# A change to a kernel

A Trainium2 kernel in raw Bass. Each change is traced through the code before it is run; then its result is given, and at the end why.

## The inputs

From the reference program:

~~~python
kernel_name = 'mk_prb_d4_jaxref_r8_578ae8'
~~~

The reference program's inputs, by name, type and shape:

~~~text
L0_attn_x: float32 [8, 512, 128]
L0_attn_Wq: float32 [128, 128]
L0_attn_bq: float32 [128]
L0_attn_Wk: float32 [128, 128]
L0_attn_bk: float32 [128]
L0_attn_Wv: float32 [128, 128]
L0_attn_bv: float32 [128]
L0_attn_temperature: float32 [16, 1, 1]
L0_ffn_w_gate: int32 [384, 128]
L0_ffn_w_up: int32 [384, 128]
L0_ffn_w_down: int32 [128, 384]
L1_attn_Wq: float32 [128, 128]
L1_attn_bq: float32 [128]
L1_attn_Wk: float32 [128, 128]
L1_attn_bk: float32 [128]
L1_attn_Wv: float32 [128, 128]
L1_attn_bv: float32 [128]
L1_attn_Wo: float32 [128, 128]
L1_attn_bo: float32 [128]
L1_ffn_r1_w: float32 [64, 134]
L1_ffn_r1_b: float32 [64]
L1_ffn_r2_w: float32 [32, 64]
L1_ffn_w_up: float32 [32, 512, 128]
L1_ffn_w_down: float32 [32, 128, 256]
L1_ffn_a_up: float32 [16, 256, 128]
L1_ffn_a_down: float32 [16, 128, 128]
L2_attn_Wq: float32 [128, 128]
L2_attn_Wk: float32 [128, 128]
L2_attn_Wv: float32 [128, 128]
L2_attn_Wm1: float32 [32, 128]
L2_attn_bm1: float32 [32]
L2_attn_Wm2: float32 [16, 32]
L2_attn_bm2: float32 [16]
L2_attn_Wproj: float32 [128, 128]
L2_attn_Wfc: float32 [512, 128]
L2_attn_Wcp: float32 [128, 512]
L2_ffn_w_g: float32 [8, 128]
L2_ffn_c_fc: float32 [8, 128, 512]
L2_ffn_c_proj: float32 [8, 512, 128]
L3_attn_Wq: float32 [128, 128]
L3_attn_Wk: float32 [128, 128]
L3_attn_Wv: float32 [128, 128]
L3_attn_Wb: float32 [128, 4]
L3_attn_conv_q_w: float32 [128, 4]
L3_attn_conv_k_w: float32 [128, 4]
L3_attn_conv_v_w: float32 [128, 4]
L3_attn_ms_w3: float32 [128, 3]
L3_attn_ms_w15: float32 [128, 15]
L3_attn_ms_w31: float32 [128, 31]
L3_attn_kernel_mix_w: float32 [96, 32]
L3_attn_channel_mixer_w: float32 [128, 128]
L3_attn_fusion_w1: float32 [140, 256]
L3_attn_fusion_b1: float32 [256]
L3_attn_fusion_w2: float32 [256, 12]
L3_attn_fusion_b2: float32 [12]
L3_attn_o_norm_w: float32 [32]
L3_attn_Wo: float32 [128, 128]
L3_ffn_v_first: float32 [4, 256, 128]
L3_ffn_capital_shares: float32 [3]
L3_ffn_ln1_w: float32 [128]
L3_ffn_ln1_b: float32 [128]
L3_ffn_ln2_w: float32 [128]
L3_ffn_ln2_b: float32 [128]
L3_ffn_Wr: float32 [128, 128]
L3_ffn_Wv: float32 [128, 128]
L3_ffn_Wo: float32 [128, 128]
L3_ffn_Ws: float32 [128, 128]
L3_ffn_K_rwkv: float32 [2, 128, 512]
L3_ffn_V_rwkv: float32 [2, 512, 128]
L3_ffn_conf_rwkv: float32 [2, 128]
L3_ffn_W1: float32 [128, 128]
L3_ffn_W2: float32 [128, 128]
L3_ffn_W3: float32 [128, 128]
L3_ffn_conf_trans: float32 [128]
L3_ffn_w_diff: float32 [128]
L3_ffn_W_aff: float32 [128, 3]
L3_ffn_W_bridge: float32 [128, 128]
~~~

## The kernel

This version passes the check below. Parts that the changes do not touch are left out, as marked.

~~~python
import itertools
from contextlib import ExitStack
import numpy as np
import concourse.bass as bass
from concourse import mybir
F32 = mybir.dt.float32
I32 = mybir.dt.int32
U32 = mybir.dt.uint32
BF16 = mybir.dt.bfloat16
F16 = mybir.dt.float16
ALU = mybir.AluOpType
ACT = mybir.ActivationFunctionType
# ... lines 13 to 125 left out
def attention0(nc, g, w, ahead):
    ctx = ExitStack()
    with ctx:
# ... lines 129 to 143 left out
        with c1:
# ... lines 145 to 153 left out
            with nc.Block() as block:
# ... lines 155 to 201 left out
                def _(a):
                    def first(b):
# ... lines 204 to 206 left out
                    first(0)
                    for b in range(FIRST):
# ... lines 209 to 214 left out
                        if b + 1 < FIRST:
                            first(b + 1)
# ... lines 217 to 239 left out
        def batches(body):
# ... lines 241 to 248 left out
        with nc.Block() as block:
# ... lines 250 to 278 left out
            def _(v):
# ... lines 280 to 328 left out
                batches(body)
# ... lines 330 to 332 left out
            def _(a):
# ... lines 334 to 347 left out
                batches(body)
            @block.tensor
            def _(pe):
# ... lines 351 to 414 left out
                batches(body)
# ... lines 416 to 607 left out
def attend1(nc, g, A, P, batches, move, ahead, Y, got, weight):
# ... lines 609 to 615 left out
    opens, ends = batches.start == 0, batches.stop == NB
    m_first, m_last = 2 * batches.start, 2 * batches.stop - 1
    ctx = ExitStack()
    with ctx:
        k = Core(nc, ctx)
        NE = 8
        tag = f"a1_{batches.start}"
# ... lines 623 to 635 left out
        for n in range(LEAD):
            next_slot("first", *divmod(n, NU))
            if n == NU - 1:
                next_slot("turn", -1)
        for m in range(NMH):
            for u in range(NU):
                if later(m, u)[0] < NMH:
                    next_slot("first", *later(m, u))
# ... lines 644 to 656 left out
        with nc.Block() as block:
            @block.sync
            def _(sp):
# ... lines 660 to 671 left out
                for b in batches:
# ... lines 673 to 685 left out
                    if b == batches.start:
# ... lines 687 to 689 left out
            def _(pool):
# ... lines 691 to 751 left out
                for b in batches:
# ... lines 753 to 756 left out
            def _(v):
                def row_max(m, u):
                    n = slot_of["first", m, u]
# ... lines 760 to 822 left out
                for b in batches:
# ... lines 824 to 831 left out
            def _(a):
# ... lines 833 to 850 left out
                for b in batches:
# ... lines 852 to 856 left out
            def _(pe):
# ... lines 858 to 862 left out
                def first_scores(m, u):
                    i, r, q = unit(u)
                    n, s, hf = slot_of["first", m, u], m // 2 % 2, m % 2
# ... lines 866 to 884 left out
                def outputs(m, hf, n, first):
# ... lines 886 to 889 left out
                    if n == 0:
                        pe.wait_ge(S["v_ready"], m + 1)
                        if not first:
# ... lines 893 to 908 left out
                def turn(m):
# ... lines 910 to 916 left out
                    if m + 1 < NMH:
                        pe.wait_ge(S["slot_read"], slot_of["first", m + 1, NU - 1] + 1)
# ... lines 919 to 955 left out
                for b in batches:
# ... lines 957 to 1042 left out
        NT = NB * R
# ... lines 1044 to 1366 left out
def expert_weights1(nc, g, k, w):
# ... lines 1368 to 1381 left out
    def first(sp):
# ... lines 1383 to 1391 left out
    E["load_up"], E["load_down"], E["load_adapter"], E["first"] = load_up, load_down, load_adapter, first
# ... lines 1393 to 1510 left out
def layer1(nc, g, w):
    ctx = ExitStack()
    with ctx:
# ... lines 1514 to 1549 left out
        with ExitStack() as until_second:
            E = expert_weights1(nc, g, Core(nc, until_second), w)
            def expert_ahead(sp, n):
                if n == 0:
                    E["first"](sp)
# ... lines 1555 to 1574 left out
GATED_EARLY = 4
def route2(nc, g, w, tops, idx_put, idx_get, mix):
    NE, CAP = 8, int(1.25 * NTOK * 2 / 8)
    NT = NB * R
    KE = 2 * NE
    ctx = ExitStack()
    with ctx:
# ... lines 1582 to 1633 left out
        with c3:
# ... lines 1635 to 1648 left out
            with nc.Block() as block:
# ... lines 1650 to 1654 left out
                def _(v):
# ... lines 1656 to 1658 left out
                    v.wait_ge(S["loaded"], 32)
                    v.wait_ge(S["off_ready"], 1)
                    v.tensor_copy(off[:], ps_c[:])
                    v.drain()
                    v.tensor_scalar(pre[:], pre[:], off[:], None, ALU.add)
                    v.drain()
                    v.scalar_tensor_tensor(valid[:], pre[:], CAP + 0.5, flat, ALU.is_lt, ALU.mult)
                    v.drain()
                    v.scalar_tensor_tensor(flat, pre[:], base[:], valid[:], ALU.add, ALU.mult).then_inc(S["D_ready"], 1)
                    for b in range(GATED_EARLY):
                        v.wait_ge(S["taken"], 5 * b + 5)
                        v.tensor_tensor(mix["gk"][:, b], mix["gk"][:, b], mix["k"][:, b], ALU.mult)
                    v.wait_ge(S["D_turned"], 1)
                    for n in range(2):
                        v.tensor_reduce(slot[n][:], ps_d[:, :, n * NE:(n + 1) * NE], AX.X, ALU.add)
                        v.drain()
                        slot_numbers(v, slot[n][:], tops[n][:], idx_put[n][:], idx_get[n][:], q[:])
                @block.scalar
                def _(a):
                    def hidden(b):
                        a.wait_ge(S["hid_done"], b + 1)
                        a.activation(hid[:, b % 2], ps_h[b % 2][:], ACT.Relu, bias=mix["bm1"][:]).then_inc(S["hid_ready"], 1)
                    hidden(0)
                    for b in range(NB):
                        if b + 1 < NB:
                            hidden(b + 1)
                        for n, name in enumerate(("v", "q", "k", "gk", "keep")):
                            i = 5 * b + n
                            a.wait_ge(S["made"], i + 1)
                            out, src = mix[name][:, b], ps_x[i % 4][:]
                            if name == "gk":
                                m = a.activation(out, src, ACT.Sigmoid, bias=mix["bm2"][:, 0:1])
                            elif name == "keep":
                                m = a.activation(out, src, ACT.Sigmoid, scale=-1.0, bias=mix["nbm2"][:])
                            else:
                                m = a.copy(out, src)
                            m.then_inc(S["taken"], 1)
                @block.tensor
                def _(pe):
                    def hidden(b):
                        if b >= 2:
                            pe.wait_ge(S["hid_ready"], b - 1)
                        pe.matmul(ps_h[b % 2][:], mix["Wm1"][:], g.XT[:, b], start=True, stop=True).then_inc(S["hid_done"], 1)
                    def sources(b):
                        if b + 1 < NB:
                            hidden(b + 1)
                        x = g.XT[:, b]
                        for n in range(5):
                            i = 5 * b + n
                            if i >= 4:
                                pe.wait_ge(S["taken"], i - 3)
                            if n < 3:
                                m = pe.matmul(ps_x[i % 4][:], mix["W"][:, (1, 2, 0)[n]], x, start=True, stop=True)
                            else:
                                if n == 3:
                                    pe.wait_ge(S["hid_ready"], b + 1)
                                m = pe.matmul(ps_x[i % 4][:], mix["Wm2"][:, n - 3], hid[:, b % 2], start=True, stop=True)
                            m.then_inc(S["made"], 1)
                    hidden(0)
                    sources(0)
                    sources(1)
                    pe.wait_ge(S["loaded"], 32)
                    pe.wait_ge(S["total_ready"], 1)
                    pe.matmul(ps_c[:], after[:], total[:], start=True, stop=True).then_inc(S["off_ready"], 1)
                    sources(2)
                    sources(3)
                    pe.wait_ge(S["D_ready"], 1)
                    for t in range(NT):
                        m = pe.transpose(ps_d[:, t], HT[:].rearrange("e b (p r) -> e b r p", r=R)[:, t // R, t % R],
                                      g.ident[0:KE, 0:KE])
                    m.then_inc(S["D_turned"], 1)
                    for b in range(4, NB):
                        sources(b)
def experts_and_scan2(nc, g, w, mix, yT, first, bufs, weights_at, put, ahead, stored):
    NE, CAP = 8, int(1.25 * NTOK * 2 / 8)
    TS = 256
    TE = CAP // TS
    TILES = NE * TE
    NF = 4
    ORDER = (0, 2, 4, 6, 1, 3, 5, 7)
# ... lines 1739 to 1745 stand in the diff
    with ctx:
        k = Core(nc, ctx)
        selI, selJ, pick = mix["selI"], mix["selJ"], mix["pick"]
        xe = k.sb("f2_xe", [128, 2, 2, C])
        xT = k.sb("f2_xT", [C, 2, TS])
        hr = k.sb("f2_hr", [128, 2, NF, TS])
        gk_e, kv = k.sb("a2m_gk_e", [128, 3, T]), k.sb("a2m_kv", [128, 2, T])
        NS = NT + 1
        state = k.sb("a2m_state", [128, NS, T])
        ps_k, ps_v, ps_d, ps_q = (k.ps(f"a2m_ps_{n}", [128, T]) for n in "kvdq")
        ps_x, ps_y = k.ps("f2_ps_x", [128, T]), k.ps("f2_ps_y", [128, T])
        ps_h = k.ps("f2_ps_h", [128, NF, TS])
        S = {n: g.sem(f"f2m_{n}") for n in ("x_turned", "xT_ready", "h_done", "r_ready", "h_ready", "y_done", "y_ready",
                                            "gated", "k_spread", "v_spread", "expanded", "k_read", "kv_done", "scanned",
                                            "state_ready", "picked", "sum_read", "q_spread")}
        xl = [g.sem(f"f2m_x_loaded{i}") for i in range(2)]
        in_rows = g.slots2.rearrange("(n p two) c -> n p (two c)", p=128, two=2)
        out_rows = g.outs2.rearrange("(n p two) c -> n p (two c)", p=128, two=2)
        with nc.Block() as block:
            @block.sync
            def _(sp):
                def load(t):
                    if t < TILES:
                        if t >= 2:
                            sp.wait_ge(S["x_turned"], t - 1)
                        sp.dma_start(xe[:, t % 2].rearrange("p h c -> p (h c)"), in_rows[t]).then_inc(xl[t % 2], 16)
                def store(t):
                    sp.wait_ge(S["y_ready"], t + 1)
                    sp.dma_start(out_rows[t], ye[:, t % 2].rearrange("p h c -> p (h c)")).then_inc(stored[t % 2], 16)
                    e = t // TE + 2
                    if t % TE == TE - 1 and e < NE:
                        sp.dma_start(up[:, e % 2], w["L2_ffn_c_fc"][e]).then_inc(wl[e % 2], 16)
                        sp.dma_start(down[:, e % 2], w["L2_proj"][e]).then_inc(wl[e % 2], 16)
                sp.wait_ge(put, 16 * 2 * NB * R)
                load(0)
                load(1)
                ahead(sp)
                load(2)
                for t in range(TILES):
                    load(t + 3)
                    if t:
                        store(t - 1)
                store(TILES - 1)
            @block.tensor
            def _(pe):
                def spread(ps, name, sel, i, turn):
                    b, t = first + i // NT, ORDER[i % NT]
                    rows = slice(32 * ((t // 2 + turn) % 4), 32 * ((t // 2 + turn) % 4) + 32)
                    return pe.matmul(ps[:], sel[rows, t % 2], mix[name][rows, b], start=True, stop=True)
                def spread_k(i):
                    if i < ALL:
                        b = first + i // NT
                        if i % NT == 0 and b >= GATED_EARLY:
                            pe.wait_ge(S["gated"], b - GATED_EARLY + 1)
                        if i:
                            pe.wait_ge(S["k_read"], i)
                        spread(ps_k, "gk", selI, i, 3).then_inc(S["k_spread"], 1)
                def spread_v(i):
                    if i < ALL:
                        if i:
                            pe.wait_ge(S["kv_done"], i)
                        spread(ps_v, "v", selJ, i, 1).then_inc(S["v_spread"], 1)
                def spread_dq(i):
                    if i:
                        pe.wait_ge(S["state_ready"], i)
                    spread(ps_d, "keep", selI, i, 3).then_inc(S["expanded"], 1)
                    spread(ps_q, "q", selI, i, 0).then_inc(S["q_spread"], 1)
                def add_up(b):
                    pe.wait_ge(S["state_ready"], (b + 1) * NT)
                    pe.wait_ge(S["xT_ready"], min((b + 1) * NT + 1, TILES))
                    for n in range(NT):
                        rows = slice(32 * (ORDER[n] // 2), 32 * (ORDER[n] // 2) + 32)
                        m = pe.matmul(ps_x[rows, :], pick[:, ORDER[n] % 2], state[:, (b * NT + n) % NS],
                                      start=(n < NT // 2), stop=(n >= NT // 2))
                    m.then_inc(S["picked"], 1)
                def turn(t):
                    if t < TILES:
                        pe.wait_ge(xl[t % 2], (t // 2 + 1) * 16)
                        if t:
                            pe.wait_ge(S["xT_ready"], t)
# ... lines 1826 to 1850 left out
                spread_v(0)
                spread_k(1)
                for s in range(TILES):
                    if s < ALL:
                        spread_dq(s)
                        spread_v(s + 1)
                        spread_k(s + 2)
                    if s % NT == 0 and 0 < s <= ALL:
                        add_up(s // NT - 1)
                    if s == 0:
                        turn(0)
                    up_products(s)
                    turn(s + 1)
                    if s:
                        down_products(s - 1)
                if ALL == TILES:
                    add_up(len(batches) - 1)
                down_products(TILES - 1)
            @block.scalar
            def _(a):
                def copy(i):
                    if i < ALL:
                        a.wait_ge(S["k_spread"], i + 1)
                        if i >= 3:
                            a.wait_ge(S["kv_done"], i - 2)
                        a.copy(gk_e[:, i % 3], ps_k[:]).then_inc(S["k_read"], 1)
                def sum_out(b):
                    a.wait_ge(S["picked"], b + 1)
                    a.copy(yT[:, first + b].rearrange("c (r p) -> c r p", r=R), ps_x[:].rearrange("c (p r) -> c r p", r=R)
                           ).then_inc(S["sum_read"], 1)
                def hidden(t):
                    a.wait_ge(S["h_done"], t + 1)
                    if t >= 2:
                        a.wait_ge(S["y_done"], t - 1)
                    rows = hr[:, t % 2]
                    a.activation(rows, ps_h[:], ACT.Relu).then_inc(S["r_ready"], 1)
                    a.drain()
                    a.activation(rows, rows, ACT.Square).then_inc(S["h_ready"], 1)
                def out(t):
                    a.wait_ge(S["y_done"], t + 1)
                    if t >= 2:
                        a.wait_ge(stored[t % 2], t // 2 * 16)
                    a.copy(ye[:, t % 2].rearrange("p h c -> p (h c)"), ps_y[:, 0:2 * C]).then_inc(S["y_ready"], 1)
                copy(0)
                copy(1)
                for s in range(TILES):
                    copy(s + 2)
                    if s % NT == 0 and 0 < s <= ALL:
                        sum_out(s // NT - 1)
                    hidden(s)
                    if s:
                        out(s - 1)
                if ALL == TILES:
                    sum_out(len(batches) - 1)
                out(TILES - 1)
            @block.vector
            def _(v):
                def gated(b):
                    v.tensor_tensor(mix["gk"][:, b], mix["gk"][:, b], mix["k"][:, b], ALU.mult).then_inc(S["gated"], 1)
                def product(i):
                    if i < ALL:
                        v.wait_ge(S["k_read"], i + 1)
                        v.wait_ge(S["v_spread"], i + 1)
                        if i >= 2:
                            v.wait_ge(S["scanned"], i - 1)
                        v.tensor_tensor(kv[:, i % 2], gk_e[:, i % 3], ps_v[:], ALU.mult).then_inc(S["kv_done"], 1)
                def scan(i):
                    v.wait_ge(S["expanded"], i + 1)
                    v.wait_ge(S["kv_done"], i + 1)
                    if i >= NS:
                        v.wait_ge(S["picked"], (i - NS) // NT + 1)
                    v.tensor_tensor_scan(state[:, i % NS], ps_d[:], kv[:, i % 2], 0.0, ALU.mult, ALU.add
                                         ).then_inc(S["scanned"], 1)
                def weigh(i):
                    v.wait_ge(S["scanned"], i + 1)
                    v.wait_ge(S["q_spread"], i + 1)
                    v.tensor_tensor(state[:, i % NS], state[:, i % NS], ps_q[:], ALU.mult).then_inc(S["state_ready"], 1)
                def take(t):
                    if t < TILES:
                        v.wait_ge(S["x_turned"], t + 1)
# ... lines 1931 to 1936 stand in the diff
                        scan(s)
                        if s == 0:
                            take(0)
                        product(s + 1)
                        weigh(s)
# ... lines 1942 to 1948 stand in the diff
    ALL = len(batches) * NT
    START = batches.start
    tag = f"a2_{START}"
    ctx = ExitStack()
    with ctx:
        k = Core(nc, ctx)
        selI, selJ, pick = mix["selI"], mix["selJ"], mix["pick"]
        gk_e, kv = k.sb(f"{tag}_gk_e", [128, 3, T]), k.sb(f"{tag}_kv", [128, 2, T])
        state = k.sb(f"{tag}_state", [128, NT, T])
        ps_k = k.ps(f"{tag}_ps_k", [128, T])
        ps_v = [k.ps(f"{tag}_ps_v{i}", [128, T]) for i in range(2)]
        ps_d = [k.ps(f"{tag}_ps_d{i}", [128, T]) for i in range(2)]
        ps_q = [k.ps(f"{tag}_ps_q{i}", [128, T]) for i in range(2)]
        ps_y = k.ps(f"{tag}_ps_y", [128, T])
        S = {n: g.sem(f"{tag}_{n}") for n in ("k_spread", "v_spread", "expanded", "k_read", "kv_done", "scanned", "state_ready", "picked",
                                           "y_read")}
        with nc.Block() as block:
            @block.sync
            def _(sp):
                ahead(sp)
            @block.tensor
            def _(pe):
                def spread(ps, name, sel, i, turn):
                    b, t = START + i // NT, ORDER[i % NT]
                    rows = slice(32 * ((t // 2 + turn) % 4), 32 * ((t // 2 + turn) % 4) + 32)
                    return pe.matmul(ps[:], sel[rows, t % 2], mix[name][rows, b], start=True, stop=True)
                def spread_k(i):
                    if i >= ALL:
                        return
                    if i:
                        pe.wait_ge(S["k_read"], i)
                    spread(ps_k, "gk", selI, i, 3).then_inc(S["k_spread"], 1)
                def spread_v(i):
                    if i >= ALL:
                        return
                    if i >= 2:
                        pe.wait_ge(S["kv_done"], i - 1)
                    spread(ps_v[i % 2], "v", selJ, i, 1).then_inc(S["v_spread"], 1)
                def spread_dq(i):
                    if i >= 2:
                        pe.wait_ge(S["scanned"], i - 1)
                        pe.wait_ge(S["state_ready"], i - 1)
                    pe.matmul(ps_q[i % 2][:, 0:128], g.ident[:], g.ident[:], start=True, stop=True)
                    spread(ps_q[i % 2], "q", selI, i, 0)
                    spread(ps_d[i % 2], "keep", selI, i, 3).then_inc(S["expanded"], 1)
                def add_up(b, half):
                    pe.wait_ge(S["state_ready"], b * NT + half * 4 + 4)
                    if half == 0 and b:
                        pe.wait_ge(S["y_read"], b)
                    for n in range(half * 4, half * 4 + 4):
                        t = ORDER[n]
                        rows = slice(32 * (t // 2), 32 * (t // 2) + 32)
                        m = pe.matmul(ps_y[rows, :], pick[:, t % 2], state[:, n], start=(half == 0), stop=(half == 1))
                    m.then_inc(S["picked"], 1)
                spread_k(0)
                spread_v(0)
                for b in range(len(batches)):
                    for n in range(NT):
                        spread_dq(b * NT + n)
                        if b * NT + n == 0:
                            spread_k(1)
                        spread_v(b * NT + n + 1)
                        spread_k(b * NT + n + 2)
                        if n == 1 and b:
                            add_up(b - 1, 1)
                        if n == 5:
                            add_up(b, 0)
                add_up(len(batches) - 1, 1)
            @block.scalar
            def _(a):
                def copy(i):
                    a.wait_ge(S["k_spread"], i + 1)
                    if i >= 3:
                        a.wait_ge(S["kv_done"], i - 2)
                    a.copy(gk_e[:, i % 3], ps_k[:]).then_inc(S["k_read"], 1)
                def sum_out(b):
                    a.wait_ge(S["picked"], b * 2 + 2)
                    a.copy(yT[:, START + b].rearrange("c (r p) -> c r p", r=R), ps_y[:].rearrange("c (p r) -> c r p", r=R)
                           ).then_inc(S["y_read"], 1)
                for b in range(len(batches)):
# ... lines 2029 to 2032 left out
                sum_out(len(batches) - 1)
# ... lines 2034 to 2205 left out
def layer2(nc, g, w):
    ctx = ExitStack()
    with ctx:
# ... lines 2209 to 2229 left out
        def scatter_beside(pool, i):
            if i == 0:
                pool.wait_ge(g.slots_zeroed, 16 * 12)
            for n in range(i * 8 // FIRST_SCANS, (i + 1) * 8 // FIRST_SCANS):
# ... lines 2234 to 2240 left out
        with experts:
# ... lines 2242 to 2248 left out
            scan2(nc, g, mix, yT, range(0, FIRST_SCANS), scatter_beside, load_first_experts)
            g.recycle_sems()
            experts_and_scan2(nc, g, w, mix, yT, FIRST_SCANS, (up, down, ye), weights_at, put, load_weights, stored)
# ... lines 2252 to 2262 left out
    NT = NB * R
# ... lines 2264 to 2357 left out
def experts3(nc, g, weights, weights_loaded, SG, HT, out_rows):
# ... lines 2359 to 2361 left out
    with ctx:
# ... lines 2363 to 2377 left out
        with nc.Block() as block:
# ... lines 2379 to 2476 left out
            def _(v):
                def gated(b):
                    v.wait_ge(S["h_done"], b * NH + 1)
                    v.tensor_tensor(hr[:, b % 2, 0], SG[:, b], ps_h[b * NH % 3][:], ALU.mult).then_inc(S["g_ready"], 1)
# ... lines 2481 to 2518 left out
                for b in range(NB + 1):
                    if b < NB:
                        gated(b)
# ... lines 2522 to 2572 left out
def chunk_inputs3(nc, g, consts, consts_loaded, VT, G, MK2, spill, mats):
    NC3 = T // 32
    ctx = ExitStack()
    with ctx:
# ... lines 2577 to 2597 left out
        with nc.Block() as block:
# ... lines 2599 to 2710 left out
            def _(v):
                def gated(b, n):
                    v.wait_ge(S["sig_ready"], 3 * b + n + 1)
                    dst = VT[:, b, PAD3:PAD3 + T] if n == 2 else y[:, b % 2, n]
                    v.tensor_tensor(dst, sg[:, n], ps_p[n][:], ALU.mult).then_inc(S["y_ready"], 1)
# ... lines 2716 to 2749 left out
                for b in range(NB):
# ... lines 2751 to 2755 left out
                    gated(b, 0)
                    gated(b, 1)
# ... lines 2758 to 2762 left out
                    gated(b, 2)
# ... lines 2764 to 3283 left out
def build(nc, w, out):
    ctx = ExitStack()
    with ctx:
# ... lines 3287 to 3301 left out
        first = Core(nc, until_l2)
        g.a0_weights = [first.sb(f"a0_w{n}", [C, C]) for n in "qkv"] + [
            first.sb("a0_bkv", [128, 2, C]), first.sb("a0_bq", [C, 1]), first.sb("a0_temp", [128, 1])]
        g.a0_loaded = nc.alloc_semaphore("a0_loaded")
        g.f0_weights = [first.sb(f"f0_wi{n}", [C, 3 * 128], I32) for n in range(3)]
        g.f0_loaded = nc.alloc_semaphore("f0_loaded")
        g.ln_cols_loaded = nc.alloc_semaphore("ln_cols_loaded")
        zeros = first.sb("zeros", [128, 1280])
# ... lines 3310 to 3466 left out
~~~

## The check

Each version is built for the chip and then run in the instruction-level simulator with its race detector on. The run must end, and the outputs must be finite and agree with the reference within bounds. A version can fail by a data race, a semaphore race, a deadlock, NaN or inf, wrong values, a read of memory that it has not written, or a refusal by the build. The simulator fills memory that was never written with NaN and refuses most reads of bytes that still belong to an earlier tile.

## Change 1, to the kernel above

~~~diff
--- before.py
+++ after.py
@@ -1739,7 +1739,7 @@
     NT = len(ORDER)
     batches = range(first, NB)
     ALL = len(batches) * NT
-    GATES = {(b - first - 1) * NT + 3: b for b in batches if b >= GATED_EARLY}
+    GATES = {(b - first - 1) * NT + 3: b for b in batches if b > max(first, GATED_EARLY - 1)}
     up, down, ye = bufs
     wl = weights_at
     ctx = ExitStack()
@@ -1931,6 +1931,7 @@
                         if t >= 2:
                             v.wait_ge(S["h_done"], t - 1)
                         v.tensor_copy(xT[:, t % 2], ps_x[:, 0:TS]).then_inc(S["xT_ready"], 1)
+                gated(first)
                 product(0)
                 for s in range(TILES):
                     if s < ALL:
@@ -1942,7 +1943,7 @@
                     take(s + 1)
                     if s in GATES:
                         gated(GATES[s])
-FIRST_SCANS = 3
+FIRST_SCANS = 4
 def scan2(nc, g, mix, yT, batches, beside, ahead):
     ORDER = (0, 2, 4, 6, 1, 3, 5, 7)
     NT = len(ORDER)
~~~

### Trace

1. The diff, hunk by hunk.
 - `GATES` now takes only `b > max(first, GATED_EARLY - 1)`; it places `gated` calls on the vector queue, which rewrite `mix["gk"][:, b]` and increment `S["gated"]`.
 - `gated(first)` is added ahead of `product(0)`; it touches `mix["gk"][:, first]`, `mix["k"][:, first]` and `S["gated"]`.
 - `FIRST_SCANS` goes from 3 to 4: `scan2` gets batches 0 to 3, `experts_and_scan2` gets `first` = 4, and `scatter_beside` divides by 4.

2. Sizes. `range(4, NB)` and `5 * b` give no number for NB, but the fallback `if ALL == TILES` matches NB = 8, T = 512: CAP = 1280, TE = 5, TILES = 40, and the old ALL = 5 * 8 = 40. The new ALL is 4 * 8 = 32, so the loop now has eight trips with experts only.

3. Is each batch's gate multiplied exactly once? `route2` runs `for b in range(GATED_EARLY)`, so 0 to 3 are done there, and `scan2` reads just 0 to 3. In the merged block `gated(4)` comes first. `GATES` keeps b = 5, 6, 7 at keys (5-4-1)*8+3 = 3, 11, 19. Each of 4 to 7 is multiplied once. Under the old expression b = 4 would have had key -5 and never run; the added call covers that.

4. Do the counts of `S["gated"]` match? `spread_k(i)` waits at i % 8 == 0 for `b - GATED_EARLY + 1`: i = 0 needs 1, i = 8 needs 2, i = 16 needs 3, i = 24 needs 4. Increments come in order from one queue: batch 4 gives 1, batch 5 gives 2 at s = 3, batch 6 gives 3 at s = 11, batch 7 gives 4 at s = 19. The tensor queue asks for i = 8 at s = 6, i = 24 at s = 22. At s = 3 the vector queue needs the spreads, `turn(4)` and `up_products(2)`, which PE issues by its own s = 3, so no cycle forms.

5. Could `gated(4)` being unconditional at the front stall or race? It has no wait; `gk` and `k` of batch 4 were written in `route2`, a completed earlier block, and `scan2` reads other batches. The next vector instruction, `product(0)`, touches `kv`, `gk_e` and `ps_v`, none written by it. The PE reader waits on the completion increment, which is attached to the `tensor_tensor`. Both inputs and the output are SBUF slices over the same partitions, so the different-start-quadrant hazard is absent.

6. The tail with ALL < TILES. Calls are guarded by `if s < ALL` or `if i < ALL`. At s = 32, `0 < s <= ALL` lets PE run `add_up(3)`: it waits `state_ready` >= 32, met by `weigh(31)`, and `xT_ready` >= min(33, 40) = 33, met by `take(32)` at vector s = 31. That take needs `x_turned` 33, from `turn(32)` at PE s = 31, before the wait. The scalar queue runs `sum_out(3)` at the same s, needing `picked` 4. After the loop, `ALL == TILES` is false, so neither final call repeats.

7. Is `ps_x` protected after that sum? `turn(33)` overwrites it; its wait on `sum_read` is in lines left out. The printed trips at s = 8, 16, 24 have the same layout, and `sum_read` reaches 4 by `sum_out(3)`. A formula such as (t-1)//8 peaks at 38//8 = 4, which is reachable; the line itself is not shown.

8. State slots: NS = 9, and `scan(31)` waits `picked` >= (31-9)//8+1 = 3, given by `add_up(2)` at PE s = 24. No slot of batch 7 is overwritten later, since no scan follows.

9. `scan2` with four batches: loops use `len(batches)`; the last `add_up(3, 1)` waits `state_ready` 3*8+8 = 32, and `sum_out(3)` waits `picked` 8, two per batch. Spreads stop at `i >= ALL`. Pools and banks do not depend on the count: PSUM 1+2+2+2+1 = 8 banks. Its vector queue is left out.

10. Scatter: i = 0 to 3 give n in 0-1, 2-3, 4-5, 6-7, eight, as i = 0 to 2 gave 0-1, 2-4, 5-7 before; over the ALL = 32 steps of `scan2` n runs 0 to 63, as over the old 24. `put` still reaches 16 * 2 * NB * R. `yT` columns: 0 to 3, then 4 to 7 through `first + b`.

11. Weighing: no printed line fails. The riskiest new access is PE reading `mix["gk"]` of batch 4 at i = 0, closed by `pe.wait_ge(S["gated"], b - GATED_EARLY + 1)`. The left-out `sum_read` wait at t = 33 remains a small doubt. The forecast is a pass.

Verdict before the run: it passes the check (chance of passing: 90 in 100).

### Result

The version passed the check. It also gave the right result on a Trainium2 chip.

## Why change 1 passed

A near version deadlocked:

~~~text
DeadlockException: Deadlock detected!
simulate(): machine quiescent with 41 timeline(s) still parked — deadlock:
  core 0 I-15634: parked on SemWait { wait: SyncWait { sync_type: semaphore, id: 119, ant_name: Some("f2m_x_turned"), wait_mode: sem_ge_imm, wait_value: Some(1), wait_reg: None }, receive_overhead_ns: 0 }
  core 0 I-15804: parked on SemWait { wait: SyncWait { sync_type: semaphore, id: 126, ant_name: Some("f2m_gated"), wait_mode: sem_ge_imm, wait_value: Some(1), wait_reg: None }, receive_overhead_ns: 29 }
[cut]
~~~

From that version to this one:

~~~diff
--- before.py
+++ after.py
@@ -1740,5 +1740,5 @@
     batches = range(first, NB)
     ALL = len(batches) * NT
-    GATES = {(b - first - 1) * NT + 3: b for b in batches if b >= GATED_EARLY}
+    GATES = {(b - first - 1) * NT + 3: b for b in batches if b > max(first, GATED_EARLY - 1)}
     up, down, ye = bufs
     wl = weights_at
@@ -1932,4 +1932,5 @@
                             v.wait_ge(S["h_done"], t - 1)
                         v.tensor_copy(xT[:, t % 2], ps_x[:, 0:TS]).then_inc(S["xT_ready"], 1)
+                gated(first)
                 product(0)
                 for s in range(TILES):
~~~

The merged block now starts at `first` = 4, equal to `GATED_EARLY`, so its first batch needs a product that `route2` has not made: `for b in range(GATED_EARLY)` covers 0 to 3. With the old dictionary, batch 4 gets the key (4-4-1)*8+3 = -5, which no `s` equals, so `gated(4)` never runs.

On the tensor queue, `spread_k(0)` stops at `pe.wait_ge(S["gated"], b - GATED_EARLY + 1)`, value 1. The next increment would come from batch 5 at s = 3, but the vector queue is held at `product(0)`, whose `k_read` depends on that spread. The message shows `f2m_gated` waiting for 1. Its `f2m_x_turned` wait for 1 is likely `load(2)` on the sync queue, starved because the tensor queue never reaches `turn(0)`.

`gated(first)` ahead of `product(0)` breaks this: it has no wait, and its operands were finished in an earlier block. The new filter removes only the key -5, which was inert; batches 5, 6 and 7 keep 3, 11 and 19, before their waits at s = 6, 14 and 22. With `first` = 3 the key of batch 4 was 3, which protected the passing kernel. The rule comes from the code and the message.

The trace in hindsight. The forecast was right. Steps 3 and 4 decided it: the key -5, the added call and the counts 1 to 4 recount correctly, as do 33 for `xT_ready`, 32 for `state_ready` and 3 for `picked`. A phrase is wrong: step 2 counts eight trips with experts only, but the trip at s = 32 also runs `add_up(3)` and `sum_out(3)`, as step 6 says, so seven are experts only; Step 2 inferred NB = 8 and 40 tiles, and step 7 guessed a form for the `sum_read` wait in left-out lines; step 9 left the vector queue of `scan2` open. The run settles the doubt over `ps_x` for the simulator, and the chip run gave the right result. Step 3 found the unreachable key but did not follow its absence to the deadlock that the near version shows.

To carry over. When a change moves the first batch of a software-pipelined block, recompute each schedule key and check that work scheduled a batch ahead still has a place for the first batch, before the first wait on its semaphore.
